# A change to a kernel

A Trainium2 kernel in raw Bass. Each change is traced through the code before it is run; then its result is given, and at the end why.

## The inputs

From the reference program:

~~~python
kernel_name = 'mk_adaln_d1_jaxref_r8_d82fc0'
~~~

The reference program's inputs, by name, type and shape:

~~~text
L0_attn_x: float32 [8, 1024, 128]
L0_attn_W1: float32 [128, 128]
L0_attn_b1: float32 [128]
L0_attn_W2: float32 [128, 16]
L0_attn_b2: float32 [16]
L0_attn_W3: float32 [128, 16]
L0_attn_b3: float32 [16]
L0_attn_Wl1: float32 [128, 128]
L0_attn_bl1: float32 [128]
L0_attn_Wl2: float32 [128, 128]
L0_attn_bl2: float32 [128]
L0_attn_Wf1: float32 [256, 128]
L0_attn_bf1: float32 [128]
L0_attn_Wf2: float32 [128, 128]
L0_attn_bf2: float32 [128]
L0_attn_state_init: float32 [1, 128, 16]
L0_attn_A: float32 [128, 16]
L0_ffn_W1: float32 [8, 128, 512]
L0_ffn_b1: float32 [8, 512]
L0_ffn_W2: float32 [8, 512, 128]
L0_ffn_b2: float32 [8, 128]
L0_ffn_Wr: float32 [128, 8]
L0_ffn_br: float32 [8]
L0_c: float32 [8, 128]
L0_wmod: float32 [128, 768]
~~~

## The kernel

This version passes the check below. Parts that the changes do not touch are left out, as marked.

~~~python
from contextlib import ExitStack
import concourse.bass as bass
from concourse import mybir
ALU = mybir.AluOpType
ACT = mybir.ActivationFunctionType
AX = mybir.AxisListType
F32 = mybir.dt.float32
BF16 = mybir.dt.bfloat16
U32 = mybir.dt.uint32
I32 = mybir.dt.int32
P = 128
B, L, D = 8, 1024, 128
N = 16
E = 8
F = 512
FC = F // P
T = B * L
CH = 512
J = CH // P
NCH = T // CH
CPB = L // CH
assert CPB == 2
DG = P // N
NQ = 4
NK = D // DG // NQ
REGION = T + P
NT = T // P + E
DEAD = E * REGION
NO_TOKEN = 1 << 20
ROW = 3 * D + 1
EPS = 1e-5
TANH_CLAMP = 20.0
SOFTPLUS_CLAMP = 30.0
W1C = F + FC
C_ID = 0
C_TRI = C_ID + P
C_SEL = C_TRI + P
C_MASK = C_SEL + NK * P
C_PRI = C_MASK + NK * NQ * 32
C_BASE = C_PRI + J * E
C_TILE = C_BASE + E
C_STEP = C_TILE + NT
C_PART = C_STEP + T // P
C_TOK = C_PART + 1
C_ALL = C_TOK + J
MASKED = NK * NQ * 32
SLOTS = 16
TILE_SLOTS = 4
RING = 8
class Item:
    def __init__(self, n, q, ring, round):
        self.n, self.q, self.ring, self.round = n, q, ring, round
    def static(self):
        return isinstance(self.n, int)
    def has(self, k):
        return not self.static() or self.n >= k
    def at(self, k):
        q = self.q + k
        return Item(self.n + k, q % self.ring, self.ring, self.round + q // self.ring)
def pipeline(engine, steps_of, total, slots, ring, loop_from, rounds, turns, before=None):
    def turn(item):
        found = []
        for k in range(-4, 5):
            other = item.at(-k)
            if item.static() and not 0 <= other.n < total:
                continue
            found += [(slot - k * slots, order, step) for order, (slot, step) in enumerate(steps_of(other))
                      if k * slots <= slot < (k + 1) * slots]
        for _, _, step in sorted(found, key=lambda x: x[0]):
            step()
    def peeled(ns):
        for n in ns:
            turn(Item(n, n % ring, ring, n // ring))
    peeled(range(turns[0], loop_from))
    with engine.Fori(0, rounds) as i:
        if before:
            before(i)
        for k in range(ring):
            turn(Item(i * ring + (loop_from + k), (loop_from + k) % ring, ring, i + (loop_from + k) // ring))
    peeled(range(loop_from + rounds * ring, turns[1]))
def build(nc, a, out):
    with ExitStack() as ctx:
        def sb(name, shape, dt=F32):
            return ctx.enter_context(nc.sbuf_tensor(name, shape, dt))
        def ps(name):
            return ctx.enter_context(nc.psum_tensor(name, [P, CH], F32))
        def sem(name):
            return ctx.enter_context(nc.semaphore(name))
        rows = nc.dram_tensor("rows", [E * REGION + P, ROW], F32, kind="Internal").ap()
        consts = sb("consts", [P, C_ALL])
        ident = consts[:, C_ID:C_ID + P]
        tri = sb("tri", [P, P], BF16)
# ... lines 93 to 114 left out
        ones = sb("ones", [P, 1])
# ... lines 116 to 120 left out
        br = sb("br", [P, E])
        ffn1 = sb("ffn1", [P, E, W1C])
        ffn2 = sb("ffn2", [P, E, FC, D])
        ffb2 = sb("ffb2", [P, E, D])
        ct = sb("ct", [P, B])
        c_work = sb("c_work", [P, 3, B])
        sc = sb("sc", [P, B])
# ... lines 128 to 131 left out
        x_in = sb("x_in", [P, NCH, J * D])
# ... lines 133 to 179 left out
        slot = sb("slot", [P, 2, J], U32)
        tok = sb("tok", [P, J])
        pad = sb("pad", [P, ROW])
        pad_at = sb("pad_at", [P, E + 1], U32)
        cnt = sb("cnt", [P, E])
        ntl = sb("ntl", [P, E])
        cum = sb("cum", [P, E])
        tile_e = sb("tile_e", [P, NT])
        tile_w = sb("tile_w", [P, 4, NT])
        tile_expert = sb("tile_expert", [P, NT], I32)
        tile_expert_3 = sb("tile_expert_3", [P, NT + 3], I32)
        tile_start = sb("tile_start", [P, NT + 3], I32)
        room = u[:, :, :, :].rearrange("p k q c -> p (k q c)")
        taken = [0]
        def in_u(*shape):
            n = 1
            for x in shape:
                n *= x
            v = room[:, taken[0]:taken[0] + n]
            taken[0] += n
            names = "abc"[:len(shape)]
            return v.rearrange(f"p ({' '.join(names)}) -> p {' '.join(names)}", **dict(zip(names, shape)))
        sc_rep = in_u(B, P)
        g_work = in_u(2, B * D)
        taken[0] = 0
        cmp = in_u(E, T // P)
        cmp2 = in_u(NT, E)
        cmp3 = in_u(NT, E)
        taken[0] = 0
        xs = in_u(RING, ROW)
        xst = in_u(2, P)
        w1s = in_u(2, W1C)
        hid = in_u(2, FC, P)
        ys = in_u(RING, 2, D)
        ids = sb("ids", [P, RING], U32)
        ps_0 = ps("ps_0")
        ps_1 = ps("ps_1")
        ps_2 = ps("ps_2")
# ... lines 218 to 221 left out
        ffn_in = sem("ffn_in")
        setup_v = sem("setup_v")
# ... lines 224 to 294 left out
        tok_next = sem("tok_next")
        row_ready = sem("row_ready")
        sent = [sem("sent0"), sem("sent1")]
        pad_ready = sem("pad_ready")
        pad_sent = sem("pad_sent")
        table_ready = sem("table_ready")
        xs_here = [sem(f"xs_here{i}") for i in range(RING)]
# ... lines 302 to 305 left out
        hid_ready = sem("hid_ready")
        y_psum = sem("y_psum")
        v_y = sem("v_y")
        y_ready = sem("y_ready")
        stored = [sem(f"stored{i}") for i in range(RING)]
        NG = NK * NQ
        POOL_K = (0, 1, 2)
        DVE_K = (3,)
        CHUNKS = dict(total=NCH, slots=SLOTS, ring=2, loop_from=3, rounds=5, turns=(-3, NCH + 4))
        TILES = dict(total=NT, slots=TILE_SLOTS, ring=RING, loop_from=6, rounds=(NT - 9) // RING,
# ... lines 316 to 318 left out
        N_W = 13
        def load_eight(e, table, at, limit):
            _, values = nc.values_load_multi_w_load_instructions(
                table[0:1, bass.ds(at, RING)], engines=[e.engine], min_val=0, max_val=limit)
            return values
        def picker(e, table, shift, ahead, limit):
            now = []
            def before(i):
                now[:] = load_eight(e, table, i * RING + (TILES["loop_from"] + ahead + shift), limit)
            def pick(t):
                if t.static():
                    return e.value_load(table[0:1, t.n + shift:t.n + shift + 1], min_val=0, max_val=limit)
                return now[(t.q - TILES["loop_from"] - ahead) % RING]
            return before, pick
        def mod_col(s, c):
            return mod_t[:, s, bass.ds(c.round, 1)]
        def x_of(c, j):
            if c.static():
                return x_in[:, c.n, j * D:(j + 1) * D]
            return x_in[:, bass.ds(c.n, 1), j * D:(j + 1) * D].rearrange("p o d -> p (o d)")
        def bank(i):
            return i % 3 if i < NG - 1 else 1
        @block.sync
        def _(e):
            def load(dst, src):
                e.dma_start(dst, src).then_inc(w_in, 16)
            e.dma_start(x_in[:, 0, :], a["x"][0]).then_inc(x_here[0], 16)
            load(smalls[:, :], a["smalls"])
            load(ct[:, :], a["cT"])
            load(wmod[:, :, :], a["wmod"].rearrange("p (s d) -> p s d", s=6))
            load(consts[:, :], a["consts"])
            load(wl1[:, :], a["Wl1"])
            load(wl2[:, :], a["Wl2"])
            load(wf1[:, :, :], a["Wf1"].rearrange("(c p) h -> p c h", p=P))
            load(wf2[:, :], a["Wf2"])
            load(w1[:, :], a["W1"])
            load(w23[:, 0, :], a["W2"])
            load(w23[:, 1, :], a["W3"])
            load(wr[:, :], a["Wr"])
            load(br[:, :], a["br"].rearrange("(o e) -> o e", o=1).to_broadcast([P, E]))
            e.dma_start(x_in[:, 1, :], a["x"][1]).then_inc(x_here[1], 16)
            e.dma_start(x_in[:, 2:NCH, :], a["x"][2:NCH].rearrange("c p t -> p c t")).then_inc(x_here[2], 16)
            e.dma_start(ffn2[:, :, :, :], a["ffn_W2"]).then_inc(ffn_in, 16)
            e.dma_start(ffn1[:, :, 0:F], a["ffn_W1"]).then_inc(ffn_in, 16)
            e.dma_start(ffn1[:, :, F:W1C], a["ffn_b1"]).then_inc(ffn_in, 16)
            e.dma_start(ffb2[:, :, :].rearrange("p e d -> p (e d)"),
                        a["ffn_b2"].rearrange("(o e) d -> o (e d)", o=1).to_broadcast([P, E * D]))\
                .then_inc(ffn_in, 16)
            def stack(c):
                e.wait_ge(parts_ready, c.n + 1)
                if c.has(2):
                    e.wait_ge(rep_ready, (c.n - 1) * NG)
                for k in range(3):
                    for qd in range(NQ):
                        e.dma_start(stk[32 * k:32 * k + 32, c.q, qd, :], part[32 * qd:32 * qd + 32, k, :])\
                            .then_inc(stk_here[c.q], 16)
            pipeline(e, lambda c: [(-8, lambda: stack(c))], **CHUNKS)
            e.wait_ge(table_ready, 1)
            e.wait_ge(sent[0], 16 * J * NCH // 2)
            e.wait_ge(sent[1], 16 * J * NCH // 2)
            e.wait_ge(pad_sent, 16 * (E + 1))
            before, start_of = picker(e, tile_start, 3, 3, DEAD)
            def tile_load(t):
                start = start_of(t)
                if t.has(RING):
                    e.wait_ge(y_ready, t.n - RING + 1)
                e.dma_start(xs[:, t.q, :], rows[bass.ds(start, P), :]).then_inc(xs_here[t.q], 16)
            pipeline(e, lambda t: [(-12, lambda: tile_load(t))], before=before, **TILES)
        @block.scalar
        def _(e):
            e.preload_act_table_set("natural_log_exp_and_others")
            e.wait_ge(w_in, 16 * N_W)
            e.activation(c_work[:, 0, :], ct[:, :], ACT.Exp, scale=-1.0).then_inc(setup_a, 1)
            e.wait_ge(setup_v, 3)
            def chunk_steps(c):
                def ln_var():
                    e.wait_ge(var_ready, c.n + 1)
                    e.activation(lnv[:, :], ve[:, :], ACT.Ln).then_inc(var_log, 1)
                def rstd():
                    e.wait_ge(var_log, c.n + 1)
                    e.activation(r0[:, :], lnv[:, :], ACT.Exp, scale=-0.5).then_inc(rstd_ready, 1)
                def h1():
                    e.wait_ge(xn_turned, c.n + 1)
                    e.wait_ge(z3_ready, c.n)
                    e.activation(h1t[:, :], ps_2[:, :], ACT.Identity, bias=mod_col(0, c), scale=mod_col(1, c))\
                        .then_inc(h1_ready, 1)
                def a1_():
                    e.wait_ge(z1_ready, c.n + 1)
                    e.activation(a1[:, :], ps_0[:, :], ACT.Relu, bias=bl1).then_inc(a1_ready, 1)
                def tanh_1():
                    e.wait_ge(tanh_arg, c.n + 1)
                    e.wait_ge(z3_ready, c.n)
                    e.activation(th[:, 1, :], th[:, 0, :], ACT.Exp, scale=2.0).then_inc(tanh_exp, 1)
                def tanh_2():
                    e.wait_ge(tanh_exp, c.n + 1)
                    e.activation(th[:, 0, :], th[:, 1, :], ACT.Ln, bias=1.0).then_inc(tanh_log, 1)
                def tanh_3():
                    e.wait_ge(tanh_log, c.n + 1)
                    e.activation(th[:, 1, :], th[:, 0, :], ACT.Exp, scale=-1.0).then_inc(tanh_ready, 1)
                def a3_():
                    e.wait_ge(z3_ready, c.n + 1)
                    e.wait_ge(z4_ready, c.n)
                    e.activation(a3[:, :], ps_1[:, :], ACT.Relu, bias=bf1_all[:, :]).then_inc(a3_ready, 1)
                def x_trans():
                    e.wait_ge(z4_ready, c.n + 1)
                    e.wait_ge(zb_ready, c.n)
                    e.wait_ge(y2_ready, c.n)
                    e.activation(xt[:, :], ps_0[:, :], ACT.Identity, bias=bf2).then_inc(xt_ready, 1)
                def c_rep():
                    e.wait_ge(zc_ready, c.n + 1)
                    if c.has(2):
                        e.wait_ge(w_pool, len(POOL_K) * (c.n - 1))
                        e.wait_ge(w_dve, len(DVE_K) * (c.n - 1))
                    e.activation(crep[:, c.q, :], ps_1[:, :], ACT.Identity, bias=b3r).then_inc(c_ready, 1)
                def softplus_1():
                    e.wait_ge(sp_arg, c.n + 1)
                    e.activation(sp[:, 1, :], sp[:, 0, :], ACT.Exp).then_inc(sp_exp, 1)
                def softplus_2():
                    e.wait_ge(sp_exp, c.n + 1)
                    e.activation(sp[:, 0, :], sp[:, 1, :], ACT.Ln, bias=1.0).then_inc(sp_log, 1)
# ... lines 439 to 445 left out
                def exp_1(i):
                    k, qd = i // NQ, i % NQ
                    e.wait_ge(rep_ready, NG * c.n + i + 1)
                    if qd == 0 and c.has(1):
                        e.wait_ge(n_summed, NK * (c.n - 1) + k + 1)
                    e.activation(u[:, k, qd, :], ps_d[bank(i)][:, :], ACT.Exp,
                                 scale=a_neg[:, NK * qd + k:NK * qd + k + 1]).then_inc(e_ready, 1)
                def exp_2(k):
                    e.wait_ge(arg_ready, NG * c.n + NQ * (k + 1))
                    e.activation(u[:, k, :, :], u[:, k, :, :], ACT.Exp, scale=-1.0, bias=1.0).then_inc(g_ready, 1)
                def x1():
                    e.wait_ge(o_turned, c.n + 1)
                    if c.has(2):
                        e.wait_ge(sent[c.q], 16 * J * c.round)
                    e.activation(row[:, c.q, :, D:2 * D], ps_x[:, :].rearrange("p (j d) -> p j d", d=D), ACT.Copy)\
                        .then_inc(x1_ready, 1)
# ... lines 462 to 468 left out
                def ln_var2():
                    e.wait_ge(var2_ready, c.n + 1)
                    e.activation(lnv2[:, :], ve2[:, :], ACT.Ln).then_inc(var2_log, 1)
                def rstd2():
                    e.wait_ge(var2_log, c.n + 1)
                    e.activation(r02[:, :], lnv2[:, :], ACT.Exp, scale=-0.5).then_inc(rstd2_ready, 1)
                def h2():
                    e.wait_ge(h2_turned, c.n + 1)
                    e.wait_ge(logits_ready, c.n)
                    e.activation(h2t[:, :], ps_x[:, :], ACT.Copy).then_inc(h2t_ready, 1)
                def probs():
                    e.wait_ge(diff_ready, c.n + 1)
                    e.activation(ex[:, :, :], df[:, :, :], ACT.Exp).then_inc(ex_ready, 1)
# ... lines 482 to 487 left out
            def gelu(t):
                e.wait_ge(hid_psum, t.n + 1)
                if t.has(2):
                    e.wait_ge(y_psum, t.n - 1)
                for f in range(FC):
                    ins = e.activation(hid[:, t.q % 2, f, :], (ps_0, ps_1)[t.q % 2][:, f * P:(f + 1) * P], ACT.Gelu,
                                       bias=w1s[:, t.q % 2, F + f:F + f + 1])
                ins.then_inc(hid_ready, 1)
            pipeline(e, lambda t: [(2, lambda: gelu(t))], **TILES)
        @block.tensor
        def _(e):
            e.wait_ge(setup_v, 1)
            for s in range(3):
                e.matmul(ps_2[:, s * B:(s + 1) * B], wmod[:, s, :], sc[:, :], start=True, stop=True)
# ... lines 502 to 508 left out
            e.wait_ge(setup_g, B)
            e.wait_ge(setup_v, 3)
            def chunk_steps(c):
                def turn():
# ... lines 513 to 518 left out
                def z1():
                    e.wait_ge(h1_ready, c.n + 1)
                    e.wait_ge(xt_ready, c.n)
                    e.matmul(ps_0[:, :], wl1[:, :], h1t[:, :], start=True, stop=True).then_inc(z1_ready, 1)
                def z2():
                    e.wait_ge(a1_ready, c.n + 1)
                    e.matmul(ps_0[:, :], wl2[:, :], a1[:, :], start=True, stop=True).then_inc(z2_ready, 1)
                def z3():
                    e.wait_ge(tanh_ready, c.n + 1)
                    e.wait_ge(c_ready, c.n)
                    if c.has(4):
                        e.wait_ge(logits_read, c.n - 3)
                    e.matmul(ps_1[:, :], wf1[:, 0, :], h1t[:, :], start=True, stop=False)
                    e.matmul(ps_1[:, :], wf1_neg2[:, :], th[:, 1, :], start=False, stop=True).then_inc(z3_ready, 1)
                def z4():
                    e.wait_ge(a3_ready, c.n + 1)
                    e.matmul(ps_0[:, :], wf2[:, :], a3[:, :], start=True, stop=True).then_inc(z4_ready, 1)
                def z5():
                    e.wait_ge(xt_ready, c.n + 1)
                    e.matmul(ps_1[:, :], w1[:, :], xt[:, :], start=True, stop=True).then_inc(z5_ready, 1)
                def zc():
                    e.wait_ge(delta_ready, c.n + 1)
                    e.matmul(ps_1[:, :], w3r[:, :, :].rearrange("p n d -> p (n d)"), xt[:, :],
                             start=True, stop=True).then_inc(zc_ready, 1)
                def zb():
                    if not c.static() or c.n + 1 < NCH:
                        e.wait_ge(h1_ready, c.n + 2)
                    e.matmul(ps_2[:, :], w2r[:, :, :].rearrange("p n d -> p (n d)"), xt[:, :],
                             start=True, stop=True).then_inc(zb_ready, 1)
                def s():
                    e.wait_ge(cb_ready, c.n + 1)
                    e.matmul(ps_2[:, :], eighth[:, :], cb[:, :], start=True, stop=True).then_inc(s_ready, 1)
# ... lines 551 to 586 left out
                def logits():
                    e.wait_ge(h2t_ready, c.n + 1)
                    e.wait_ge(c_ready, min(c.n + 4, NCH) if c.static() else c.n + 4)
                    for j in range(J):
                        ins = e.matmul(ps_1[:, j * E:(j + 1) * E], h2t[:, j * P:(j + 1) * P], wr[:, :],
                                       start=True, stop=True)
                    ins.then_inc(logits_ready, 1)
                def ranks():
                    e.wait_ge(oh_ready, c.n + 1)
                    e.wait_ge(x1_ready, min(c.n + 2, NCH) if c.static() else c.n + 2)
                    for j in range(J):
                        for i in range(j):
# ... lines 599 to 607 left out
            pipeline(e, chunk_steps, **CHUNKS)
            e.wait_ge(table_ready, 1)
            e.wait_ge(ffn_in, 64)
            before, expert_of = picker(e, tile_expert_3, 3, -1, E - 1)
            def tile_steps(t):
                def turn():
                    e.wait_ge(xs_here[t.q], 16 * (t.round + 1))
                    if t.has(2):
                        e.wait_ge(xst_ready, t.n - 1)
                    e.transpose(ps_d[t.q % 2][:, 0:P], xs[:, t.q, 0:D], ident).then_inc(xs_turned, 1)
                def first():
                    e.wait_ge(xst_ready, t.n + 1)
                    e.wait_ge(w1s_ready, t.n + 1)
                    if t.has(2):
                        e.wait_ge(hid_ready, t.n - 1)
                    for f in range(FC):
                        ins = e.matmul((ps_0, ps_1)[t.q % 2][:, f * P:(f + 1) * P],
                                       w1s[:, t.q % 2, f * P:(f + 1) * P], xst[:, t.q % 2, :], start=True, stop=True)
                    ins.then_inc(hid_psum, 1)
                def second():
                    x = expert_of(t)
                    e.wait_ge(hid_ready, t.n + 1)
                    if t.has(2):
                        e.wait_ge(v_y, 2 * t.n - 3)
                    for f in range(FC):
                        ins = e.matmul((ps_o, ps_x)[t.q % 2][:, 0:D], hid[:, t.q % 2, f, :],
                                       ffn2[:, bass.ds(x, 1), f, :].rearrange("p o d -> p (o d)"),
                                       start=(f == 0), stop=(f == FC - 1))
                    ins.then_inc(y_psum, 1)
                return [(-4, turn), (0, first), (5, second)]
            pipeline(e, tile_steps, before=before, **TILES)
        @block.vector
        def _(e):
            steps = [0]
            def then(ins):
                steps[0] += 1
                ins.then_inc(setup_chain, 1)
                e.wait_ge(setup_chain, steps[0])
# ... lines 646 to 650 left out
            e.memset(ones[:, :], 1.0)
            e.tensor_copy(sc_rep[:, :, :], sc[:, :].unsqueeze(2).broadcast_to([P, B, P])).then_inc(setup_v, 1)
            e.memset(ones_bf[:, :], 1.0)
            e.tensor_scalar(wf1_neg2[:, :], wf1[:, 1, :], -2.0, None, ALU.mult)
# ... lines 655 to 687 left out
                def stats_():
                    before()
                    for j in range(J):
                        ins = e.bn_stats(st[:, j, :], src(j))
                    ins.then_inc(own, 1)
                def sums():
                    e.wait_ge(own, 5 * c.n + 1)
                    e.tensor_tensor(m[:, 0, :], st[:, :, 1], st[:, :, 4], ALU.add)
                    e.tensor_tensor(m[:, 1, :], st[:, :, 1], st[:, :, 4], ALU.subtract)
                    e.tensor_tensor(m[:, 2, :], st[:, :, 2], st[:, :, 5], ALU.add).then_inc(own, 1)
                def moments():
                    e.wait_ge(own, 5 * c.n + 2)
                    e.tensor_tensor(m[:, 3, :], m[:, 1, :], m[:, 1, :], ALU.mult)
                    e.tensor_scalar(m[:, 4, :], m[:, 2, :], 1.0 / D, EPS, ALU.mult, ALU.add)
                    e.tensor_scalar(m[:, 5, :], m[:, 0, :], 0.5, None, ALU.mult).then_inc(own, 1)
                def variance():
                    e.wait_ge(own, 5 * c.n + 3)
                    e.scalar_tensor_tensor(out=v[:, :], in0=m[:, 3, :], scalar=0.25, in1=m[:, 4, :],
                                           op0=ALU.mult, op1=ALU.add).then_inc(ready, 1)
                def newton_1():
                    e.wait_ge(rstd, c.n + 1)
                    e.tensor_tensor(w[:, 0, :], first[:, :], first[:, :], ALU.mult).then_inc(own, 1)
                def newton_2():
                    e.wait_ge(own, 5 * c.n + 4)
                    e.scalar_tensor_tensor(out=w[:, 1, :], in0=w[:, 0, :], scalar=-0.5, in1=v[:, :],
                                           op0=ALU.mult, op1=ALU.mult).then_inc(own, 1)
                def newton_3():
                    e.wait_ge(own, 5 * c.n + 5)
                    e.scalar_tensor_tensor(out=w[:, 2, :], in0=w[:, 1, :], scalar=1.5, in1=first[:, :],
                                           op0=ALU.add, op1=ALU.mult).then_inc(done, 1)
                return list(zip(slots, (stats_, sums, moments, variance, newton_1, newton_2, newton_3)))
            def chunk_steps(c):
# ... lines 720 to 730 left out
                def tanh_in():
                    e.wait_ge(z2_ready, c.n + 1)
                    e.tensor_scalar(th[:, 0, :], ps_0[:, :], bl2, TANH_CLAMP, ALU.add, ALU.min)\
                        .then_inc(tanh_arg, 1)
                def softplus_in():
                    e.wait_ge(z5_ready, c.n + 1)
                    e.tensor_scalar(sp[:, 0, :], ps_1[:, :], b1, SOFTPLUS_CLAMP, ALU.add, ALU.min)\
                        .then_inc(sp_arg, 1)
                def softplus_out():
                    e.wait_ge(sp_log, c.n + 1)
                    e.wait_ge(dx_ready, c.n)
                    e.scalar_tensor_tensor(out=delta[:, :], in0=ps_1[:, :], scalar=b1, in1=sp[:, 0, :],
                                           op0=ALU.add, op1=ALU.max).then_inc(delta_ready, 1)
                def rest_():
                    e.wait_ge(part0_ready, c.n + 1)
                    e.tensor_tensor(rest[:, :], delta[:, :], part[:, 0, :], ALU.subtract).then_inc(v_split, 1)
                def part_1():
                    e.wait_ge(v_split, 2 * c.n + 1)
                    e.tensor_copy(part[:, 1, :], rest[:, :]).then_inc(v_split, 1)
                def part_2():
                    e.wait_ge(v_split, 2 * c.n + 2)
                    e.tensor_tensor(part[:, 2, :], rest[:, :], part[:, 1, :], ALU.subtract)\
                        .then_inc(parts_ready, 1)
                def cb_():
                    e.wait_ge(zb_ready, c.n + 1)
                    e.wait_ge(c_ready, c.n + 1)
                    e.wait_ge(s_ready, c.n)
                    e.scalar_tensor_tensor(out=cb[:, :], in0=ps_2[:, :], scalar=b2r, in1=crep[:, c.q, :],
                                           op0=ALU.add, op1=ALU.mult).then_inc(cb_ready, 1)
# ... lines 760 to 766 left out
                def arg(i):
                    k, qd = i // NQ, i % NQ
                    g = NK * qd + k
                    e.wait_ge(e_ready, NG * c.n + i + 1)
                    e.scalar_tensor_tensor(out=u[:, k, qd, :], in0=ps_d[bank(i)][:, :], scalar=a_pos[:, g:g + 1],
                                           in1=u[:, k, qd, :], op0=ALU.mult, op1=ALU.add).then_inc(arg_ready, 1)
                def weighed(k):
                    e.wait_ge(g_ready, NK * c.n + k + 1)
                    e.tensor_tensor(u[:, k, :, :], u[:, k, :, :],
                                    crep[:, c.q, :].unsqueeze(1).broadcast_to([P, NQ, CH]), ALU.mult)\
                        .then_inc(w_dve, 1)
                def first_term():
                    e.wait_ge(n_summed, NK * (c.n + 1))
                    e.wait_ge(y2_ready, c.n + 1)
                    e.wait_ge(o_turned, c.n)
                    e.scalar_tensor_tensor(out=o[:, :], in0=ps_o[:, :], scalar=mod_col(2, c), in1=y2[:, c.q, :],
                                           op0=ALU.mult, op1=ALU.add).then_inc(o_ready, 1)
                def mod_copy():
                    if c.q == 0:
                        e.wait_ge(h2_ready, c.n)
                        e.tensor_copy(mod_c[:, :, :], mod_r[:, bass.ds(c.round, 1), 0:2, :]
                                      .rearrange("p o s d -> p (o s) d"))
# ... lines 789 to 792 left out
                def shift():
                    e.wait_ge(rstd2_done, c.n + 1)
                    e.scalar_tensor_tensor(out=nw2[:, 3, :], in0=mv2[:, 5, :], scalar=-1.0, in1=nw2[:, 2, :],
                                           op0=ALU.mult, op1=ALU.mult).then_inc(shift_ready, 1)
                def logit():
                    e.wait_ge(logits_ready, c.n + 1)
                    e.tensor_tensor(lg[:, :, :], ps_1[:, 0:J * E].rearrange("p (j e) -> p j e", e=E),
                                    br[:, :].unsqueeze(1).broadcast_to([P, J, E]), ALU.add).then_inc(logits_read, 1)
                def largest():
                    e.wait_ge(logits_read, c.n + 1)
                    e.tensor_reduce(mx[:, :], lg[:, :, :], AX.X, ALU.max).then_inc(v_route, 1)
                def compare():
                    e.wait_ge(v_route, 5 * c.n + 1)
                    e.tensor_tensor(df[:, :, :], lg[:, :, :], mx[:, :].unsqueeze(2).broadcast_to([P, J, E]),
                                    ALU.subtract).then_inc(diff_ready, 1)
                def score_():
                    e.wait_ge(diff_ready, c.n + 1)
                    e.scalar_tensor_tensor(out=score[:, :, :], in0=df[:, :, :], scalar=0.0,
                                           in1=consts[:, C_PRI:C_PRI + J * E].rearrange("p (j e) -> p j e", e=E),
                                           op0=ALU.is_ge, op1=ALU.mult).then_inc(v_route, 1)
                def best():
                    e.wait_ge(v_route, 5 * c.n + 2)
                    e.tensor_reduce(ms[:, :], score[:, :, :], AX.X, ALU.max).then_inc(v_route, 1)
# ... lines 816 to 822 left out
                def denominator():
                    e.wait_ge(ex_ready, c.n + 1)
                    e.tensor_reduce(se[:, :], ex[:, :, :], AX.X, ALU.add).then_inc(v_route, 1)
                def gate_():
                    e.wait_ge(v_route, 5 * c.n + 4)
                    e.reciprocal(gate[:, :], se[:, :]).then_inc(v_route, 1)
# ... lines 829 to 835 left out
                def next_tokens():
                    e.wait_ge(v_place, 3 * c.n + 1)
                    e.tensor_scalar(tok[:, :], tok[:, :], float(CH), None, ALU.add).then_inc(tok_next, 1)
                def place_1():
                    e.wait_ge(counts_ready, c.n + 1)
# ... lines 841 to 847 left out
                def place_2():
                    e.wait_ge(ranks_read, c.n + 1)
                    e.tensor_tensor(picked[:, :, :], pos[:, :, :], oh[:, :, :], ALU.mult).then_inc(v_place, 1)
                def place_3():
                    e.wait_ge(v_place, 3 * c.n + 2)
                    e.tensor_reduce(slotf[:, :], picked[:, :, :], AX.X, ALU.add).then_inc(v_place, 1)
                def place_4():
                    e.wait_ge(v_place, 3 * c.n + 3)
                    e.wait_ge(tok_next, c.n + 1)
                    e.tensor_copy(slot[:, c.q, :], slotf[:, :]).then_inc(row_ready, 1)
# ... lines 858 to 865 left out
            pipeline(e, chunk_steps, **CHUNKS)
            e.wait_ge(row_ready, NCH)
            total = base[:, NCH % 2, :]
            start = consts[:, C_BASE:C_BASE + E]
            then(e.tensor_scalar(pad_at[:, 0:E], total, consts[:, C_PART:C_PART + 1], None, ALU.add))
            e.tensor_scalar(pad_at[:, E:E + 1], consts[:, C_PART:C_PART + 1], float(DEAD), None, ALU.add)\
                .then_inc(pad_ready, 1)
            then(e.tensor_tensor(cnt[:, :], total, start, ALU.subtract))
            then(e.tensor_tensor(cmp[:, :, :], cnt[:, :].unsqueeze(2).broadcast_to([P, E, T // P]),
                                 consts[:, C_STEP:C_STEP + T // P].unsqueeze(1).broadcast_to([P, E, T // P]),
                                 ALU.is_gt))
            then(e.tensor_reduce(ntl[:, :], cmp[:, :, :], AX.X, ALU.add))
            then(e.tensor_copy(cum[:, 0:1], ntl[:, 0:1]))
            for x in range(1, E):
                then(e.tensor_tensor(cum[:, x:x + 1], cum[:, x - 1:x], ntl[:, x:x + 1], ALU.add))
            tiles = consts[:, C_TILE:C_TILE + NT]
            then(e.tensor_tensor(cmp2[:, :, :], tiles.unsqueeze(2).broadcast_to([P, NT, E]),
                                 cum[:, :].unsqueeze(1).broadcast_to([P, NT, E]), ALU.is_ge))
            then(e.tensor_reduce(tile_e[:, :], cmp2[:, :, :], AX.X, ALU.add))
            then(e.tensor_tensor(cmp3[:, :, :], cmp2[:, :, :], ntl[:, :].unsqueeze(1).broadcast_to([P, NT, E]),
                                 ALU.mult))
            then(e.tensor_reduce(tile_w[:, 0, :], cmp3[:, :, :], AX.X, ALU.add))
            then(e.tensor_tensor(tile_w[:, 1, :], tiles, tile_w[:, 0, :], ALU.subtract))
            then(e.tensor_scalar(tile_w[:, 2, :], tile_e[:, :], float(E), float(P), ALU.is_lt, ALU.mult))
            then(e.tensor_tensor(tile_w[:, 3, :], tile_w[:, 1, :], tile_w[:, 2, :], ALU.mult))
            then(e.scalar_tensor_tensor(out=tile_w[:, 1, :], in0=tile_e[:, :], scalar=float(REGION),
                                        in1=tile_w[:, 3, :], op0=ALU.mult, op1=ALU.add))
            then(e.tensor_copy(tile_start[:, 3:], tile_w[:, 1, :]))
            then(e.tensor_scalar(tile_expert[:, :], tile_e[:, :], float(E - 1), None, ALU.min))
            e.tensor_scalar(tile_expert_3[:, 3:], tile_e[:, :], float(E - 1), None, ALU.min).then_inc(table_ready, 1)
            e.wait_ge(table_ready, 1)
            e.wait_ge(ffn_in, 64)
            before_w, expert_w = picker(e, tile_expert, 0, 2, E - 1)
            before_b, expert_b = picker(e, tile_expert_3, 3, -1, E - 1)
            def tile_steps(t):
                def fetch():
                    x = expert_w(t)
                    if t.has(2):
                        e.wait_ge(hid_ready, t.n - 1)
                    e.tensor_copy(w1s[:, t.q % 2, :], ffn1[:, bass.ds(x, 1), :].rearrange("p o f -> p (o f)"))\
                        .then_inc(w1s_ready, 1)
                def turned():
                    e.wait_ge(xs_turned, t.n + 1)
                    if t.has(2):
                        e.wait_ge(hid_psum, t.n - 1)
                    e.tensor_copy(xst[:, t.q % 2, :], ps_d[t.q % 2][:, 0:P]).then_inc(xst_ready, 1)
                def finish_1():
                    x = expert_b(t)
                    e.wait_ge(y_psum, t.n + 1)
                    if t.has(RING):
                        e.wait_ge(stored[t.q], 16 * t.round)
                    e.tensor_tensor(ys[:, t.q, 0, :], (ps_o, ps_x)[t.q % 2][:, 0:D],
                                    ffb2[:, bass.ds(x, 1), :].rearrange("p o d -> p (o d)"), ALU.add).then_inc(v_y, 1)
                    e.tensor_copy(ids[:, t.q:t.q + 1], xs[:, t.q, ROW - 1:ROW].bitcast(U32))
                def finish_2():
                    e.wait_ge(v_y, 2 * t.n + 1)
                    e.tensor_tensor(ys[:, t.q, 1, :], ys[:, t.q, 0, :], xs[:, t.q, 2 * D:3 * D], ALU.mult)\
                        .then_inc(v_y, 1)
                def finish_3():
                    e.wait_ge(v_y, 2 * t.n + 2)
                    e.tensor_tensor(ys[:, t.q, 0, :], ys[:, t.q, 1, :], xs[:, t.q, D:2 * D], ALU.add)\
                        .then_inc(y_ready, 1)
                return [(-6, fetch), (-3, turned), (7, finish_1), (8, finish_2), (9, finish_3)]
            def before(i):
                before_w(i)
                before_b(i)
            pipeline(e, tile_steps, before=before, **TILES)
        @block.gpsimd
        def _(e):
            e.wait_ge(setup_v, 3)
            naught = e.alloc_register("naught")
            last_row = e.alloc_register("last_row")
            e.reg_mov(naught, 0)
            def chunk_steps(c):
                def weighed(k):
                    e.wait_ge(g_ready, NK * c.n + k + 1)
                    e.tensor_tensor(u[:, k, :, :], u[:, k, :, :],
                                    crep[:, c.q, :].unsqueeze(1).broadcast_to([P, NQ, CH]), ALU.mult)\
                        .then_inc(w_pool, 1)
                def dx_():
                    e.wait_ge(delta_ready, c.n + 1)
                    e.wait_ge(xt_ready, c.n + 1)
                    e.wait_ge(y2_ready, c.n)
                    e.tensor_tensor(dx[:, :], delta[:, :], xt[:, :], ALU.mult).then_inc(dx_ready, 1)
                def h2():
                    e.wait_ge(xn2_ready, c.n + 1)
                    e.tensor_tensor(hm[:, :, :], xn2[:, :, :],
                                    mod_c[:, 1, :].unsqueeze(1).broadcast_to([P, J, D]), ALU.mult)\
                        .then_inc(pool_own, 1)
                    e.wait_ge(pool_own, c.n + 1)
                    e.tensor_tensor(row[:, c.q, :, 0:D], hm[:, :, :],
                                    mod_c[:, 0, :].unsqueeze(1).broadcast_to([P, J, D]), ALU.add)\
                        .then_inc(h2_ready, 1)
                def send():
                    e.wait_ge(row_ready, c.n + 1)
                    e.wait_ge(h2_ready, c.n + 1)
                    e.reg_add(last_row, naught, E * REGION + P - 1)
                    for j in range(J):
                        e.indirect_dma_start(rows, bass.IndirectOffsetOnAxis(ap=slot[:, c.q, j:j + 1], axis=0),
                                             row[:, c.q, j, :], None, bounds_check=last_row,
                                             oob_is_err=True).then_inc(sent[c.q], 16)
                return [(NQ * k + 8, lambda k=k: weighed(k)) for k in POOL_K] + [(-10, dx_), (37, h2), (50, send)]
            pipeline(e, chunk_steps, **CHUNKS)
            e.wait_ge(pad_ready, 1)
            e.reg_add(last_row, naught, E * REGION + P - 1)
            for x in range(E + 1):
                e.indirect_dma_start(rows, bass.IndirectOffsetOnAxis(ap=pad_at[:, x:x + 1], axis=0), pad[:, :],
                                     None, bounds_check=last_row, oob_is_err=True).then_inc(pad_sent, 16)
            def store(t):
                e.wait_ge(y_ready, t.n + 1)
                e.reg_add(last_row, naught, T - 1)
                e.indirect_dma_start(out, bass.IndirectOffsetOnAxis(ap=ids[:, t.q:t.q + 1], axis=0),
                                     ys[:, t.q, 0, :], None, bounds_check=last_row, oob_is_err=False)\
                    .then_inc(stored[t.q], 16)
            pipeline(e, lambda t: [(10, lambda: store(t))], **TILES)
            for q in range(RING):
                e.wait_ge(stored[q], 16 * NT // RING)
def shape_constants(np):
    k = np.zeros((P, C_ALL), np.float32)
# ... lines 985 to 991 left out
            at = C_MASK + (NK * q + b) * 32
            k[:, at:at + 32] = np.arange(32)[None, :] == (DG * b + d8)[:, None]
    k[:, C_PRI:C_PRI + J * E] = np.tile(E - np.arange(E), J)
    k[:, C_BASE:C_BASE + E] = np.arange(E) * REGION
    k[:, C_TILE:C_TILE + NT] = np.arange(NT)
    k[:, C_STEP:C_STEP + T // P] = np.arange(T // P) * P
    k[:, C_PART] = p
    k[:, C_TOK:C_TOK + J] = p[:, None] * J + np.arange(J)
    return k
def kernel(**inputs):
# ... lines 1002 to 1005 left out
    def by_group(m):
        return m.reshape(D // DG, DG, N).transpose(2, 1, 0).reshape(P, D // DG)
    def col(x):
        return x.reshape(-1, 1)
# ... lines 1010 to 1028 left out
    args = {n[:-5]: nc.dram_tensor(n, x.shape, F32, kind="ExternalInput").ap() for n, x in arrays.items()}
    out = nc.dram_tensor("out_dram", [T, D], F32, kind="ExternalOutput").ap()
# ... lines 1031 to 1034 left out
~~~

## The check

Each version is built for the chip and then run in the instruction-level simulator with its race detector on. The run must end, and the outputs must be finite and agree with the reference within bounds. A version can fail by a data race, a semaphore race, a deadlock, NaN or inf, wrong values, a read of memory that it has not written, or a refusal by the build. The simulator fills memory that was never written with NaN and refuses most reads of bytes that still belong to an earlier tile.

## Change 1, to the kernel above

~~~diff
--- before.py
+++ after.py
@@ -23,15 +23,15 @@
 DG = P // N
 NQ = 4
 NK = D // DG // NQ
-REGION = T + P
+REGION = P + T
 NT = T // P + E
-DEAD = E * REGION
+ROUND = float(1 << 23)
 NO_TOKEN = 1 << 20
 ROW = 3 * D + 1
 EPS = 1e-5
 TANH_CLAMP = 20.0
 SOFTPLUS_CLAMP = 30.0
-W1C = F + FC
+W1C = F + FC + D
 C_ID = 0
 C_TRI = C_ID + P
 C_SEL = C_TRI + P
@@ -39,8 +39,8 @@
 C_PRI = C_MASK + NK * NQ * 32
 C_BASE = C_PRI + J * E
 C_TILE = C_BASE + E
-C_STEP = C_TILE + NT
-C_PART = C_STEP + T // P
+C_LOW = C_TILE + NT
+C_PART = C_LOW + E * E
 C_TOK = C_PART + 1
 C_ALL = C_TOK + J
 MASKED = NK * NQ * 32
@@ -86,7 +86,7 @@
             return ctx.enter_context(nc.psum_tensor(name, [P, CH], F32))
         def sem(name):
             return ctx.enter_context(nc.semaphore(name))
-        rows = nc.dram_tensor("rows", [E * REGION + P, ROW], F32, kind="Internal").ap()
+        rows = nc.dram_tensor("rows", [E * REGION, ROW], F32, kind="Internal").ap()
         consts = sb("consts", [P, C_ALL])
         ident = consts[:, C_ID:C_ID + P]
         tri = sb("tri", [P, P], BF16)
@@ -121,7 +121,6 @@
         br = sb("br", [P, E])
         ffn1 = sb("ffn1", [P, E, W1C])
         ffn2 = sb("ffn2", [P, E, FC, D])
-        ffb2 = sb("ffb2", [P, E, D])
         ct = sb("ct", [P, B])
         c_work = sb("c_work", [P, 3, B])
         sc = sb("sc", [P, B])
@@ -180,11 +179,11 @@
         slot = sb("slot", [P, 2, J], U32)
         tok = sb("tok", [P, J])
         pad = sb("pad", [P, ROW])
-        pad_at = sb("pad_at", [P, E + 1], U32)
-        cnt = sb("cnt", [P, E])
+        cnt = sb("cnt", [P, 3, E])
+        step = sb("step", [P, 2, E - 1])
+        below = sb("below", [P, E, E])
         ntl = sb("ntl", [P, E])
         cum = sb("cum", [P, E])
-        tile_e = sb("tile_e", [P, NT])
         tile_w = sb("tile_w", [P, 4, NT])
         tile_expert = sb("tile_expert", [P, NT], I32)
         tile_expert_3 = sb("tile_expert_3", [P, NT + 3], I32)
@@ -202,16 +201,14 @@
         sc_rep = in_u(B, P)
         g_work = in_u(2, B * D)
         taken[0] = 0
-        cmp = in_u(E, T // P)
-        cmp2 = in_u(NT, E)
-        cmp3 = in_u(NT, E)
+        past = in_u(2, NT, E - 1)
         taken[0] = 0
         xs = in_u(RING, ROW)
         xst = in_u(2, P)
-        w1s = in_u(2, W1C)
         hid = in_u(2, FC, P)
         ys = in_u(RING, 2, D)
-        ids = sb("ids", [P, RING], U32)
+        assert taken[0] <= NK * NQ * CH
+        w1s = x_in[:, :, :].rearrange("p c t -> p (c t)")[:, 0:4 * W1C].rearrange("p (q f) -> p q f", q=4)
         ps_0 = ps("ps_0")
         ps_1 = ps("ps_1")
         ps_2 = ps("ps_2")
@@ -295,7 +292,6 @@
         tok_next = sem("tok_next")
         row_ready = sem("row_ready")
         sent = [sem("sent0"), sem("sent1")]
-        pad_ready = sem("pad_ready")
         pad_sent = sem("pad_sent")
         table_ready = sem("table_ready")
         xs_here = [sem(f"xs_here{i}") for i in range(RING)]
@@ -360,10 +356,12 @@
             e.dma_start(x_in[:, 2:NCH, :], a["x"][2:NCH].rearrange("c p t -> p c t")).then_inc(x_here[2], 16)
             e.dma_start(ffn2[:, :, :, :], a["ffn_W2"]).then_inc(ffn_in, 16)
             e.dma_start(ffn1[:, :, 0:F], a["ffn_W1"]).then_inc(ffn_in, 16)
-            e.dma_start(ffn1[:, :, F:W1C], a["ffn_b1"]).then_inc(ffn_in, 16)
-            e.dma_start(ffb2[:, :, :].rearrange("p e d -> p (e d)"),
-                        a["ffn_b2"].rearrange("(o e) d -> o (e d)", o=1).to_broadcast([P, E * D]))\
-                .then_inc(ffn_in, 16)
+            e.dma_start(ffn1[:, :, F:F + FC], a["ffn_b1"]).then_inc(ffn_in, 16)
+            e.dma_start(ffn1[:, :, F + FC:W1C], a["ffn_b2"].rearrange("(o e) d -> o e d", o=1)
+                        .to_broadcast([P, E, D])).then_inc(ffn_in, 16)
+            e.wait_ge(setup_v, 3)
+            for x in range(E):
+                e.dma_start(rows[x * REGION:x * REGION + P, :], pad[:, :]).then_inc(pad_sent, 16)
             def stack(c):
                 e.wait_ge(parts_ready, c.n + 1)
                 if c.has(2):
@@ -376,12 +374,12 @@
             e.wait_ge(table_ready, 1)
             e.wait_ge(sent[0], 16 * J * NCH // 2)
             e.wait_ge(sent[1], 16 * J * NCH // 2)
-            e.wait_ge(pad_sent, 16 * (E + 1))
-            before, start_of = picker(e, tile_start, 3, 3, DEAD)
+            e.wait_ge(pad_sent, 16 * E)
+            before, start_of = picker(e, tile_start, 3, 3, E * REGION - P)
             def tile_load(t):
                 start = start_of(t)
                 if t.has(RING):
-                    e.wait_ge(y_ready, t.n - RING + 1)
+                    e.wait_ge(stored[t.q], 16 * t.round)
                 e.dma_start(xs[:, t.q, :], rows[bass.ds(start, P), :]).then_inc(xs_here[t.q], 16)
             pipeline(e, lambda t: [(-12, lambda: tile_load(t))], before=before, **TILES)
         @block.scalar
@@ -491,7 +489,7 @@
                     e.wait_ge(y_psum, t.n - 1)
                 for f in range(FC):
                     ins = e.activation(hid[:, t.q % 2, f, :], (ps_0, ps_1)[t.q % 2][:, f * P:(f + 1) * P], ACT.Gelu,
-                                       bias=w1s[:, t.q % 2, F + f:F + f + 1])
+                                       bias=w1s[:, t.q % 4, F + f:F + f + 1])
                 ins.then_inc(hid_ready, 1)
             pipeline(e, lambda t: [(2, lambda: gelu(t))], **TILES)
         @block.tensor
@@ -622,7 +620,7 @@
                         e.wait_ge(hid_ready, t.n - 1)
                     for f in range(FC):
                         ins = e.matmul((ps_0, ps_1)[t.q % 2][:, f * P:(f + 1) * P],
-                                       w1s[:, t.q % 2, f * P:(f + 1) * P], xst[:, t.q % 2, :], start=True, stop=True)
+                                       w1s[:, t.q % 4, f * P:(f + 1) * P], xst[:, t.q % 2, :], start=True, stop=True)
                     ins.then_inc(hid_psum, 1)
                 def second():
                     x = expert_of(t)
@@ -866,43 +864,37 @@
             pipeline(e, chunk_steps, **CHUNKS)
             e.wait_ge(row_ready, NCH)
             total = base[:, NCH % 2, :]
-            start = consts[:, C_BASE:C_BASE + E]
-            then(e.tensor_scalar(pad_at[:, 0:E], total, consts[:, C_PART:C_PART + 1], None, ALU.add))
-            e.tensor_scalar(pad_at[:, E:E + 1], consts[:, C_PART:C_PART + 1], float(DEAD), None, ALU.add)\
-                .then_inc(pad_ready, 1)
-            then(e.tensor_tensor(cnt[:, :], total, start, ALU.subtract))
-            then(e.tensor_tensor(cmp[:, :, :], cnt[:, :].unsqueeze(2).broadcast_to([P, E, T // P]),
-                                 consts[:, C_STEP:C_STEP + T // P].unsqueeze(1).broadcast_to([P, E, T // P]),
-                                 ALU.is_gt))
-            then(e.tensor_reduce(ntl[:, :], cmp[:, :, :], AX.X, ALU.add))
-            then(e.tensor_copy(cum[:, 0:1], ntl[:, 0:1]))
-            for x in range(1, E):
-                then(e.tensor_tensor(cum[:, x:x + 1], cum[:, x - 1:x], ntl[:, x:x + 1], ALU.add))
-            tiles = consts[:, C_TILE:C_TILE + NT]
-            then(e.tensor_tensor(cmp2[:, :, :], tiles.unsqueeze(2).broadcast_to([P, NT, E]),
-                                 cum[:, :].unsqueeze(1).broadcast_to([P, NT, E]), ALU.is_ge))
-            then(e.tensor_reduce(tile_e[:, :], cmp2[:, :, :], AX.X, ALU.add))
-            then(e.tensor_tensor(cmp3[:, :, :], cmp2[:, :, :], ntl[:, :].unsqueeze(1).broadcast_to([P, NT, E]),
-                                 ALU.mult))
-            then(e.tensor_reduce(tile_w[:, 0, :], cmp3[:, :, :], AX.X, ALU.add))
-            then(e.tensor_tensor(tile_w[:, 1, :], tiles, tile_w[:, 0, :], ALU.subtract))
-            then(e.tensor_scalar(tile_w[:, 2, :], tile_e[:, :], float(E), float(P), ALU.is_lt, ALU.mult))
-            then(e.tensor_tensor(tile_w[:, 3, :], tile_w[:, 1, :], tile_w[:, 2, :], ALU.mult))
-            then(e.scalar_tensor_tensor(out=tile_w[:, 1, :], in0=tile_e[:, :], scalar=float(REGION),
-                                        in1=tile_w[:, 3, :], op0=ALU.mult, op1=ALU.add))
-            then(e.tensor_copy(tile_start[:, 3:], tile_w[:, 1, :]))
-            then(e.tensor_scalar(tile_expert[:, :], tile_e[:, :], float(E - 1), None, ALU.min))
-            e.tensor_scalar(tile_expert_3[:, 3:], tile_e[:, :], float(E - 1), None, ALU.min).then_inc(table_ready, 1)
+            then(e.tensor_tensor(cnt[:, 0, :], total, consts[:, C_BASE:C_BASE + E], ALU.subtract))
+            then(e.tensor_scalar(cnt[:, 1, :], cnt[:, 0, :], 1.0 / P, (P - 1) / 2 / P, ALU.mult, ALU.add))
+            then(e.tensor_scalar(cnt[:, 2, :], cnt[:, 1, :], ROUND, None, ALU.add))
+            then(e.tensor_scalar(ntl[:, :], cnt[:, 2, :], ROUND, None, ALU.subtract))
+            e.tensor_tensor(step[:, 0, :], total[:, 1:E], total[:, 0:E - 1], ALU.subtract)
+            then(e.tensor_tensor(below[:, :, :], ntl[:, :].unsqueeze(1).broadcast_to([P, E, E]),
+                                 consts[:, C_LOW:C_LOW + E * E].rearrange("p (x y) -> p x y", x=E), ALU.mult))
+            then(e.tensor_reduce(cum[:, :], below[:, :, :], AX.X, ALU.add))
+            e.scalar_tensor_tensor(out=step[:, 1, :], in0=ntl[:, 0:E - 1], scalar=float(P), in1=step[:, 0, :],
+                                   op0=ALU.mult, op1=ALU.add)
+            then(e.tensor_scalar(tile_w[:, 0, :], consts[:, C_TILE:C_TILE + NT], cum[:, E - 1:E], None, ALU.min))
+            then(e.tensor_tensor(past[:, 0, :, :], tile_w[:, 0, :].unsqueeze(2).broadcast_to([P, NT, E - 1]),
+                                 cum[:, 0:E - 1].unsqueeze(1).broadcast_to([P, NT, E - 1]), ALU.is_gt))
+            e.tensor_reduce(tile_w[:, 1, :], past[:, 0, :, :], AX.X, ALU.add)
+            then(e.tensor_tensor(past[:, 1, :, :], past[:, 0, :, :],
+                                 step[:, 1, :].unsqueeze(1).broadcast_to([P, NT, E - 1]), ALU.mult))
+            then(e.tensor_reduce(tile_w[:, 2, :], past[:, 1, :, :], AX.X, ALU.add))
+            then(e.scalar_tensor_tensor(out=tile_w[:, 3, :], in0=tile_w[:, 0, :], scalar=-float(P),
+                                        in1=tile_w[:, 2, :], op0=ALU.mult, op1=ALU.add))
+            e.tensor_scalar(tile_start[:, 3:], tile_w[:, 3, :], total[:, 0:1], None, ALU.add)
+            e.tensor_copy(tile_expert[:, :], tile_w[:, 1, :])
+            e.tensor_copy(tile_expert_3[:, 3:], tile_w[:, 1, :]).then_inc(table_ready, 1)
             e.wait_ge(table_ready, 1)
             e.wait_ge(ffn_in, 64)
-            before_w, expert_w = picker(e, tile_expert, 0, 2, E - 1)
-            before_b, expert_b = picker(e, tile_expert_3, 3, -1, E - 1)
+            before, expert_of = picker(e, tile_expert, 0, 2, E - 1)
             def tile_steps(t):
                 def fetch():
-                    x = expert_w(t)
-                    if t.has(2):
-                        e.wait_ge(hid_ready, t.n - 1)
-                    e.tensor_copy(w1s[:, t.q % 2, :], ffn1[:, bass.ds(x, 1), :].rearrange("p o f -> p (o f)"))\
+                    x = expert_of(t)
+                    if t.has(4):
+                        e.wait_ge(v_y, 2 * t.n - 7)
+                    e.tensor_copy(w1s[:, t.q % 4, :], ffn1[:, bass.ds(x, 1), :].rearrange("p o f -> p (o f)"))\
                         .then_inc(w1s_ready, 1)
                 def turned():
                     e.wait_ge(xs_turned, t.n + 1)
@@ -910,13 +902,11 @@
                         e.wait_ge(hid_psum, t.n - 1)
                     e.tensor_copy(xst[:, t.q % 2, :], ps_d[t.q % 2][:, 0:P]).then_inc(xst_ready, 1)
                 def finish_1():
-                    x = expert_b(t)
                     e.wait_ge(y_psum, t.n + 1)
                     if t.has(RING):
                         e.wait_ge(stored[t.q], 16 * t.round)
                     e.tensor_tensor(ys[:, t.q, 0, :], (ps_o, ps_x)[t.q % 2][:, 0:D],
-                                    ffb2[:, bass.ds(x, 1), :].rearrange("p o d -> p (o d)"), ALU.add).then_inc(v_y, 1)
-                    e.tensor_copy(ids[:, t.q:t.q + 1], xs[:, t.q, ROW - 1:ROW].bitcast(U32))
+                                    w1s[:, t.q % 4, F + FC:W1C], ALU.add).then_inc(v_y, 1)
                 def finish_2():
                     e.wait_ge(v_y, 2 * t.n + 1)
                     e.tensor_tensor(ys[:, t.q, 1, :], ys[:, t.q, 0, :], xs[:, t.q, 2 * D:3 * D], ALU.mult)\
@@ -926,9 +916,6 @@
                     e.tensor_tensor(ys[:, t.q, 0, :], ys[:, t.q, 1, :], xs[:, t.q, D:2 * D], ALU.add)\
                         .then_inc(y_ready, 1)
                 return [(-6, fetch), (-3, turned), (7, finish_1), (8, finish_2), (9, finish_3)]
-            def before(i):
-                before_w(i)
-                before_b(i)
             pipeline(e, tile_steps, before=before, **TILES)
         @block.gpsimd
         def _(e):
@@ -959,22 +946,17 @@
                 def send():
                     e.wait_ge(row_ready, c.n + 1)
                     e.wait_ge(h2_ready, c.n + 1)
-                    e.reg_add(last_row, naught, E * REGION + P - 1)
+                    e.reg_add(last_row, naught, E * REGION - 1)
                     for j in range(J):
                         e.indirect_dma_start(rows, bass.IndirectOffsetOnAxis(ap=slot[:, c.q, j:j + 1], axis=0),
                                              row[:, c.q, j, :], None, bounds_check=last_row,
                                              oob_is_err=True).then_inc(sent[c.q], 16)
                 return [(NQ * k + 8, lambda k=k: weighed(k)) for k in POOL_K] + [(-10, dx_), (37, h2), (50, send)]
             pipeline(e, chunk_steps, **CHUNKS)
-            e.wait_ge(pad_ready, 1)
-            e.reg_add(last_row, naught, E * REGION + P - 1)
-            for x in range(E + 1):
-                e.indirect_dma_start(rows, bass.IndirectOffsetOnAxis(ap=pad_at[:, x:x + 1], axis=0), pad[:, :],
-                                     None, bounds_check=last_row, oob_is_err=True).then_inc(pad_sent, 16)
             def store(t):
                 e.wait_ge(y_ready, t.n + 1)
                 e.reg_add(last_row, naught, T - 1)
-                e.indirect_dma_start(out, bass.IndirectOffsetOnAxis(ap=ids[:, t.q:t.q + 1], axis=0),
+                e.indirect_dma_start(out, bass.IndirectOffsetOnAxis(ap=xs[:, t.q, ROW - 1:ROW].bitcast(U32), axis=0),
                                      ys[:, t.q, 0, :], None, bounds_check=last_row, oob_is_err=False)\
                     .then_inc(stored[t.q], 16)
             pipeline(e, lambda t: [(10, lambda: store(t))], **TILES)
@@ -992,9 +974,9 @@
             at = C_MASK + (NK * q + b) * 32
             k[:, at:at + 32] = np.arange(32)[None, :] == (DG * b + d8)[:, None]
     k[:, C_PRI:C_PRI + J * E] = np.tile(E - np.arange(E), J)
-    k[:, C_BASE:C_BASE + E] = np.arange(E) * REGION
-    k[:, C_TILE:C_TILE + NT] = np.arange(NT)
-    k[:, C_STEP:C_STEP + T // P] = np.arange(T // P) * P
+    k[:, C_BASE:C_BASE + E] = np.arange(E) * REGION + P
+    k[:, C_TILE:C_TILE + NT] = np.arange(NT) + 1
+    k[:, C_LOW:C_LOW + E * E] = np.tril(np.ones((E, E))).reshape(-1)
     k[:, C_PART] = p
     k[:, C_TOK:C_TOK + J] = p[:, None] * J + np.arange(J)
     return k
~~~

### Trace

1. Hunks in order.
- Constants: `REGION` stays 8320, `DEAD` goes, `ROUND` = 2^23, `W1C` goes from 516 to 644.
- `C_STEP` (64 columns) becomes `C_LOW` (64 columns).
- `rows` loses its last 128 rows and has 66560.
- `ffb2`, `pad_at`, `tile_e`, `ids`, `pad_ready` go. `cnt` becomes [P,3,8]; `step`, `below`, `past` are new. `w1s` becomes four slots inside `x_in`.
- Sync: b2 loads into `ffn1[:, :, 516:644]`. Eight plain DMAs write `pad` to the first 128 rows of each region after `setup_v` ≥ 3. `pad_sent` waits for 128. `tile_load` waits on `stored[t.q]` instead of `y_ready`.
- Scalar and tensor read `w1s` slot `t.q % 4`.
- Vector: new table arithmetic, `fetch` waits on `v_y`, `finish_1` takes its bias from `w1s`.
- GpSimd: new bound, pad scatter removed, `store` takes offsets from `xs`.
- Host: `C_BASE` gains 128, `C_TILE` counts from 1, `C_LOW` is lower-triangular.

2. Space. `ffn1` grows by 8·128·4 = 4096 bytes and `ffb2` frees 4096; the rest is a few hundred bytes. `w1s` needs 2576 of the 8192 floats of `x_in`. In `u`: 3080 + 256 + 1024 + 2048 = 6408 ≤ 8192, so the assert holds.

3. Is `pad` written before the early pad DMAs? Sync waits on `setup_v` ≥ 3. The writer of `pad` and the increment that brings `setup_v` to 3 lie in the left-out setup lines 655 to 687, so the printed lines neither close this nor show a fault. Scalar, tensor and GpSimd all use the same count as the end of setup.

4. Do pad rows overlap token rows? Pads cover x·8320 to x·8320+127. Slots start at `C_BASE` = x·8320+128, provided the left-out initialisation of `base` reads `C_BASE`, which the subtraction for `cnt` presumes. A region holds 128 + 8192 rows, so the last possible slot is 66559, equal to the bound `E * REGION - 1`. The two sets are disjoint. Sync waits for `sent` at 512 each and `pad_sent` at 8·16 = 128 before any load.

5. Tile counts. `cnt[:,1]` = n/128 + 0.49609. n=0 rounds to 0; n=1 gives 0.5039, rounding to 1; n=128 gives 1.496, rounding to 1; n=129 gives 1.5039, rounding to 2. All values are exact in fp32 and none is a tie. Adding 2^23 and storing fp32 rounds to an integer, so `ntl` = ceil(n/128). `below[x,y]` = ntl[y]·(y ≤ x), so `cum` is inclusive.

6. Tile starts. With i = min(tile+1, cum[7]), expert e is the number of x < 7 with i > cum[x]. The start is total[0] − 128i + Σ_{x<e}(total[x+1] − total[x] + 128·ntl[x]) = total[e] − 128(i − cum[e−1]). Tiles run backward from the end. Example n=200, e=0: total = 328, tile 1 starts at 200, tile 2 at 72; rows 72 to 127 are pad, rows 128 to 199 tokens. The lowest start is above x·8320 since 128·ntl − n < 128, and the highest is ≤ 66432, the picker limit. An empty expert repeats `cum` and is skipped. Every loaded row is written. Values stay below 2^24.

7. Surplus tiles. Σ ntl ≤ 71 < NT = 72, so at least one tile is clamped and repeats the last real tile. It scatters the same values to the same `out` rows. In the old code such tiles read `DEAD` pad rows, whose index is dropped by `oob_is_err=False` if it is `NO_TOKEN`. Is a repeated store ordered after the first? This is taken up in step 12.

8. Same-engine reads in the table code. The Trainium skill page "VectorE: DVE Perf Modes" says a same-engine read after a write needs a semaphore or an intervening op. `step[:,0]` is written without `then`, but the next instruction increments `setup_chain` and the engine waits; its reader comes two ops later. `step[:,1]` and `tile_w[:,1]` each have a `then` instruction between write and read. `tile_start` and `tile_expert` are followed by the copy that raises `table_ready`. The old code already published `pad_at` behind a wait, but here the closing fact is the strict FIFO queue plus the later increment and wait.

9. `past` and `w1s` reuse. `past` sits in `u` where `cmp` sat, after `row_ready` ≥ 16. `w1s` covers `x_in` floats 0 to 2575, chunks 0 to 5. Their readers are in left-out steps, but each chunk's `row_ready` follows from logits that depend on x1, and vector waits for `row_ready` ≥ 16 and `table_ready` before the first `fetch`. `ffn_in` ≥ 64 still counts four DMAs.

10. Slot ring of `w1s`. `fetch(t)` sits at time 4t−6 and waits `v_y` ≥ 2t−7 = 2(t−4)+1, the increment of `finish_1(t−4)`, at time 4(t−4)+7 = 4t−9, earlier on the same queue. For t=4 the wait is 1; for t=71 it is 135. `finish_1(t−4)` waited on `y_psum`, which follows `hid_ready` and `hid_psum`, so gelu and `first` of t−4 are done. `finish_1(t)` reads a slot whose `fetch` precedes it through `w1s_ready`, `hid_psum`, `hid_ready`, `y_psum`. RING = 8 is a multiple of 4, so the slot is static in the loop.

11. Ring of `xs`. `store` now reads its offsets from `xs`, and `tile_load(t)` waits `stored[q]` ≥ 16·round, the completion of store(t−8): t=8 waits 16 on `stored[0]`, t=71 waits 128 on `stored[7]`. store(t−8) needs only `y_ready` ≥ t−7, which needs loads up to t−8 on sync. On tensor, `turn(t)` at 4t−4 comes after `second(t−8)`; no cycle forms. Store t cannot fire before load t, so each wait is met by one increment only.

12. Repeated stores to `out`. Let L be the last real tile, L ≤ 70. `store(L)` waits `y_ready` ≥ L+1 and issues its scatter, raising `stored[L % 8]`. `store(L+1)` waits only `y_ready` ≥ L+2. That chain passes through `finish_1(L+1)` and `tile_load(L+1)`, which wait on `stored[(L+1) % 8]`, the store of tile L−7, not of tile L. No wait on `stored[L % 8]` precedes the issue. Both tiles load the same `rows` window, so their offsets name the same token rows; the last tile holds at least one real token. The Trainium skill page "DMA: Bandwidth & Descriptors" says two DMAs on one engine or queue are not ordered and only the completion semaphore orders them. Two DMA writes therefore hit the same DRAM bytes unordered. The bytes are equal, so the output values are unharmed.

13. Weighing. The arithmetic, rings and bounds close, and no build refusal or deadlock shows. The printed lines show one unordered pair that exists for any input: step 12, write against write in `out`. The Trainium skill does not say how the detector treats the footprint of indirect scatters; if it does not track those rows, the equal values let the run pass. Step 3 rests on unseen lines and would be met earlier, as a race or unwritten read of `pad`, but is only possible. The forecast is a data race on `out` between the last real tile's store and its repeat.

Verdict before the run: it fails with a data race (chance of passing: 42 in 100).

### Result

The version failed with a data race.

~~~text
RaceCondition: Single-core race (core 0)
WRITE(out_dram) without proper synchronization with prior op WRITE(out_dram) that updates stored1 to 144, but this WRITE only waited on stored1 >= 128. Both are SDMA packets (numbered per (queue, engine) ring, over the whole run, in the order their producers registered them): prior is packet #129 on SWDGE queue 0 (qPoolDynamic) engine 2; current is packet #130 on SWDGE queue 0 (qPoolDynamic) engine 2: same ring (engine 2), but no packet from #129 up to (not including) #130 carries DMB or WB, and a bit on the later packet itself orders nothing before it. Remedy: DMB or WB on the earlier packet  [cut]
Prior Instruction I-6632 :  PL DMACopy out=[dt.float32@out_dram_set:[[128, 8192], [1, 128]]] in=[dt.float32@u_set+4616:[[8192, 128], [1, 128]], dt.uint32@u_set+769:[[8192, 128], [1, 1]], R[Pool_last_row]] queue=qPoolDynamic mode=Copy oob_is_err=False cce_op=AluOpType.bypass single_packet=False ant_dge_precooked=False  update:S[stored1]+=16
Current Instruction I-6635 :  PL DMACopy out=[dt.float32@out_dram_set:[[128, 8192], [1, 128]]] in=[dt.float32@u_set+4872:[[8192, 128], [1, 128]], dt.uint32@u_set+1154:[[8192, 128], [1, 1]], R[Pool_last_row]] queue=qPoolDynamic mode=Copy oob_is_err=False cce_op=AluOpType.bypass single_packet=False ant_dge_precooked=False  update:S[stored2]+=16
~~~

## Trying a fix

Step 12 found it. Prior I-6632 takes `stored1` to 144, so it stores tile 65; current I-6635 increments `stored2`, so it is tile 66, the surplus repeat, having waited only for `stored1` >= 128. Surplus tiles need rows without tokens: rows 0 to 127 are all pad.

~~~diff
--- before.py
+++ after.py
@@ -884,5 +884,7 @@
             then(e.scalar_tensor_tensor(out=tile_w[:, 3, :], in0=tile_w[:, 0, :], scalar=-float(P),
                                         in1=tile_w[:, 2, :], op0=ALU.mult, op1=ALU.add))
-            e.tensor_scalar(tile_start[:, 3:], tile_w[:, 3, :], total[:, 0:1], None, ALU.add)
+            then(e.tensor_scalar(tile_w[:, 2, :], tile_w[:, 3, :], total[:, 0:1], None, ALU.add))
+            then(e.tensor_tensor(tile_w[:, 3, :], tile_w[:, 0, :], consts[:, C_TILE:C_TILE + NT], ALU.is_ge))
+            e.tensor_tensor(tile_start[:, 3:], tile_w[:, 2, :], tile_w[:, 3, :], ALU.mult)
             e.tensor_copy(tile_expert[:, :], tile_w[:, 1, :])
             e.tensor_copy(tile_expert_3[:, 3:], tile_w[:, 1, :]).then_inc(table_ready, 1)
~~~

The clamped index is at least the tile's own index only for real tiles, so surplus starts become 0. Their loads see only `pad`, whose offsets, likely `NO_TOKEN`, lie past `T - 1` and are dropped, as the old `DEAD` rows were. Real tiles name disjoint tokens. Each reused plane of `tile_w` is rewritten after a `then`; no space or semaphore is added. The remaining risk is a second fault in the last tiles, which the failing run had not finished. Chance of passing: 88 in 100.

The patched version passed the check.

The run confirms that no scatters to `out` clash any more; the patched version was not run on a chip. The patch cures the fault by giving surplus tiles rows without tokens, and adds no wait between stores. It gives up only two more waited Vector instructions in the table code; every part of the change stays. That rows 0 to 127 hold only pad also rests on the left-out start value of `base`, and that their offsets are dropped rests on the left-out fill of `pad`.

## Why change 1 failed

The rule, from the Trainium skill page "DMA: Bandwidth & Descriptors", is that one queue does not order a DMA's write after an earlier DMA's write; a wait for the earlier one's completion semaphore does. The original `store` had the same `y_ready` wait; what protected it was that surplus tiles started at `DEAD`, a pad block. By the code both scatters of the failing version carry equal bytes, so likely only the checker objects; not run on a chip.

The trace in hindsight. Step 12 decided it, built on step 7's bound Σ ntl ≤ 71 < 72.

Step 12, "No wait on `stored[L % 8]` precedes the issue", is false: `tile_load(L)` and `finish_1(L)` wait on it, for 128 here, the store of tile L−8; the wait for 144 is what is missing.

The result settles step 13's doubt: the detector tracks indirect scatters. Steps 3, 4, 7 and 9 rested on left-out lines. The patched version keeps the early `pad` DMAs of step 3, and the simulator reports no fault there.

To carry over. When a change alters where DMAs write, as here through the surplus tiles of a fixed-length loop, check whether two of them can then write the same bytes, and if so whether the later one is issued only after a wait for the earlier one's full completion count.
